# A periodic Pool memset into a new one-column tile, interleaved with the second stretch of row gathers

A Trainium2 kernel in raw Bass, reviewed for correctness before it was run.

## The reference

~~~python
import numpy as np
import jax
import jax.numpy as jnp
def _softmax(x, axis=-1):
    return jax.nn.softmax(x, axis=axis)
def _gelu(x):
    return jax.nn.gelu(x, approximate=True)
def _silu(x):
    return jax.nn.silu(x)
def _sigmoid(x):
    return jax.nn.sigmoid(x)
def _layernorm(x, axis=-1, eps=1e-05):
    m = jnp.mean(x, axis=axis, keepdims=True)
    v = jnp.var(x, axis=axis, keepdims=True)
    return (x - m) / jnp.sqrt(v + eps)
def _scatter_add(tgt, idx, src, axis=0):
    return tgt.at[idx].add(src)
def _segment_sum(src, seg, n):
    return jax.ops.segment_sum(src, seg, n)
kernel_name = 'mk_gps_d1_gnn_r32_65b0d6'
def setup_inputs(seed: int=0):
    np.random.seed(seed)
    _w = jnp.asarray
    def _rec_inputs():
        import jax
        import jax.numpy as jnp
        _gk = jax.random.key(seed)
        x = -0.0002117 + 1 * jax.random.normal(jax.random.fold_in(_gk, 1), (3125, 256), jnp.float32)
        _s = jax.random.randint(jax.random.fold_in(_gk, 2), (25000,), 0, 3125, jnp.int32)
        _d = jax.random.randint(jax.random.fold_in(_gk, 3), (25000,), 0, 3125, jnp.int32)
        _loop = jnp.arange(3125, dtype=jnp.int32)
        src = jnp.concatenate([_s, _d, _loop])
        dst = jnp.concatenate([_d, _s, _loop])
        _o = jnp.argsort(dst, stable=True)
        src = src[_o]
        dst = dst[_o]
        edge_weight = jax.random.uniform(jax.random.fold_in(_gk, 12), (53125,), jnp.float32, 0.0, 1)
        return (x, src, dst, edge_weight)
    x, src, dst, edge_weight = _rec_inputs()
    def _L0_gnn_setup():
        import jax, jax.numpy as jnp
        import numpy as np
        N_NODES = 3125
        N_EDGES = 100000
        D_IN = 256
        D_OUT = 256
        key = jax.random.key(seed)
        k1, k2, k3, k4, k5 = jax.random.split(key, 5)
        X = jax.random.normal(k1, (N_NODES, D_IN), dtype=jnp.float32)
        edge_row = jax.random.randint(k2, (N_EDGES,), 0, N_NODES, dtype=jnp.int32)
        edge_col = jax.random.randint(k3, (N_EDGES,), 0, N_NODES, dtype=jnp.int32)
        edge_val = jax.random.uniform(k4, (N_EDGES,), dtype=jnp.float32)
        W = jax.random.normal(k5, (D_OUT, D_IN), dtype=jnp.float32) * (6.0 / (D_IN + D_OUT)) ** 0.5
        b = jnp.zeros((D_OUT,), dtype=jnp.float32)
        return {'X': X, 'edge_row': edge_row, 'edge_col': edge_col, 'edge_val': edge_val, 'W': W, 'b': b}
    _L0_gnn_all = _L0_gnn_setup()
    _L0_gnn_in = {k: v for k, v in _L0_gnn_all.items() if k in ('W', 'b')}
    del _L0_gnn_all
    def _L0_mix_setup():
        import jax, jax.numpy as jnp
        import numpy as np
        N, F, C, H = (32, 128, 256, 8)
        D = C // H
        EPS_ATTN = 1e-06
        EPS_LN = 1e-05
        def layer_norm(x, g, b):
            mu = jnp.mean(x, axis=-1, keepdims=True)
            var = jnp.var(x, axis=-1, keepdims=True)
            return (x - mu) * jax.lax.rsqrt(var + EPS_LN) * g + b
        key = jax.random.key(seed)
        ks = jax.random.split(key, 8)
        s = 1.0 / np.sqrt(C)
        return {'x': jax.random.normal(ks[0], (N, F, C), jnp.float32), 'Wqkv': jax.random.uniform(ks[1], (3 * C, C), jnp.float32, -s, s), 'ln1_g': jnp.ones((C,), jnp.float32), 'ln1_b': jnp.zeros((C,), jnp.float32), 'W1': jax.random.uniform(ks[2], (C, C), jnp.float32, -s, s), 'b1': jax.random.uniform(ks[3], (C,), jnp.float32, -s, s), 'W2': jax.random.uniform(ks[4], (C, C), jnp.float32, -s, s), 'b2': jax.random.uniform(ks[5], (C,), jnp.float32, -s, s), 'ln2_g': jnp.ones((C,), jnp.float32), 'ln2_b': jnp.zeros((C,), jnp.float32)}
    _L0_mix_all = _L0_mix_setup()
    _L0_mix_in = {k: v for k, v in _L0_mix_all.items() if k in ('Wqkv', 'ln1_g', 'ln1_b', 'W1', 'b1', 'W2', 'b2', 'ln2_g', 'ln2_b')}
    del _L0_mix_all
    def _L0_ffn_setup():
        import math
        import jax, jax.numpy as jnp
        import numpy as np
        CAPACITY_FACTOR = 1.25
        TOP_K = 2
        LN_EPS = 1e-05
        def _layer_norm(x, gamma, beta):
            mu = jnp.mean(x, axis=-1, keepdims=True)
            var = jnp.var(x, axis=-1, keepdims=True)
            return (x - mu) * jax.lax.rsqrt(var + LN_EPS) * gamma + beta
        key = jax.random.key(seed)
        ks = jax.random.split(key, 4)
        B, S, D, F, E = (8, 128, 256, 512, 8)
        x = jax.random.normal(ks[0], (B, S, D), dtype=jnp.float32)
        Wr = jax.random.normal(ks[1], (D, E), dtype=jnp.float32) / np.sqrt(D)
        br = jnp.zeros((E,), jnp.float32)
        W1 = jax.random.normal(ks[2], (E, D, F), dtype=jnp.float32) / np.sqrt(D)
        b1 = jnp.zeros((E, F), jnp.float32)
        W2 = jax.random.normal(ks[3], (E, F, D), dtype=jnp.float32) / np.sqrt(F)
        b2 = jnp.zeros((E, D), jnp.float32)
        gamma = jnp.ones((D,), jnp.float32)
        beta = jnp.zeros((D,), jnp.float32)
        return {'x': x, 'Wr': Wr, 'br': br, 'W1': W1, 'b1': b1, 'W2': W2, 'b2': b2, 'gamma': gamma, 'beta': beta}
    _L0_ffn_all = _L0_ffn_setup()
    _L0_ffn_in = {k: v for k, v in _L0_ffn_all.items() if k in ('Wr', 'br', 'W1', 'b1', 'W2', 'b2', 'gamma', 'beta')}
    del _L0_ffn_all
    return {'x': x, 'src': src, 'dst': dst, 'edge_weight': edge_weight, 'L0_gnn_W': _L0_gnn_in['W'], 'L0_gnn_b': _L0_gnn_in['b'], 'L0_mix_Wqkv': _L0_mix_in['Wqkv'], 'L0_mix_ln1_g': _L0_mix_in['ln1_g'], 'L0_mix_ln1_b': _L0_mix_in['ln1_b'], 'L0_mix_W1': _L0_mix_in['W1'], 'L0_mix_b1': _L0_mix_in['b1'], 'L0_mix_W2': _L0_mix_in['W2'], 'L0_mix_b2': _L0_mix_in['b2'], 'L0_mix_ln2_g': _L0_mix_in['ln2_g'], 'L0_mix_ln2_b': _L0_mix_in['ln2_b'], 'L0_ffn_Wr': _L0_ffn_in['Wr'], 'L0_ffn_br': _L0_ffn_in['br'], 'L0_ffn_W1': _L0_ffn_in['W1'], 'L0_ffn_b1': _L0_ffn_in['b1'], 'L0_ffn_W2': _L0_ffn_in['W2'], 'L0_ffn_b2': _L0_ffn_in['b2'], 'L0_ffn_gamma': _L0_ffn_in['gamma'], 'L0_ffn_beta': _L0_ffn_in['beta']}
def reference(x, src, dst, edge_weight, L0_gnn_W, L0_gnn_b, L0_mix_Wqkv, L0_mix_ln1_g, L0_mix_ln1_b, L0_mix_W1, L0_mix_b1, L0_mix_W2, L0_mix_b2, L0_mix_ln2_g, L0_mix_ln2_b, L0_ffn_Wr, L0_ffn_br, L0_ffn_W1, L0_ffn_b1, L0_ffn_W2, L0_ffn_b2, L0_ffn_gamma, L0_ffn_beta):
    import jax
    import jax.numpy as jnp
    def _L0_gnn_ref(X, edge_row, edge_col, edge_val, W, b):
        import jax, jax.numpy as jnp
        import numpy as np
        N_NODES = 3125
        N_EDGES = 100000
        D_IN = 256
        D_OUT = 256
        msgs = edge_val[:, None] * X[edge_col]
        h = jax.ops.segment_sum(msgs, edge_row, num_segments=N_NODES)
        return h @ W.T + b
    def _L0_mix_ref(x, Wqkv, ln1_g, ln1_b, W1, b1, W2, b2, ln2_g, ln2_b):
        import jax, jax.numpy as jnp
        import numpy as np
        N, F, C, H = (32, 128, 256, 8)
        D = C // H
        EPS_ATTN = 1e-06
        EPS_LN = 1e-05
        def layer_norm(x, g, b):
            mu = jnp.mean(x, axis=-1, keepdims=True)
            var = jnp.var(x, axis=-1, keepdims=True)
            return (x - mu) * jax.lax.rsqrt(var + EPS_LN) * g + b
        n, f, c = x.shape
        qkv = jnp.einsum('nfc,oc->nfo', x, Wqkv)
        q, k, v = jnp.split(qkv, 3, axis=-1)
        q = q.reshape(n, f, H, D)
        k = k.reshape(n, f, H, D)
        v = v.reshape(n, f, H, D)
        q = jax.nn.elu(q) + 1.0
        k = jax.nn.elu(k) + 1.0
        kv = jnp.einsum('nshd,nshm->nhmd', k, v)
        ksum = jnp.sum(k, axis=1)
        z = 1.0 / (jnp.einsum('nlhd,nhd->nlh', q, ksum) + EPS_ATTN)
        t = jnp.einsum('nlhd,nhmd,nlh->nlhm', q, kv, z)
        t = t.reshape(n, f, c)
        x1 = layer_norm(t + x, ln1_g, ln1_b)
        h = jax.nn.gelu(jnp.einsum('nfc,oc->nfo', x1, W1) + b1, approximate=False)
        y = jnp.einsum('nfc,oc->nfo', h, W2) + b2
        return layer_norm(y + x1, ln2_g, ln2_b)
    def _L0_ffn_ref(x, Wr, br, W1, b1, W2, b2, gamma, beta):
        import math
        import jax, jax.numpy as jnp
        import numpy as np
        CAPACITY_FACTOR = 1.25
        TOP_K = 2
        LN_EPS = 1e-05
        def _layer_norm(x, gamma, beta):
            mu = jnp.mean(x, axis=-1, keepdims=True)
            var = jnp.var(x, axis=-1, keepdims=True)
            return (x - mu) * jax.lax.rsqrt(var + LN_EPS) * gamma + beta
        B, S, D = x.shape
        E = Wr.shape[1]
        N = B * S
        K = TOP_K
        logits = jnp.mean(x, axis=1) @ Wr + br
        routing_weights = jax.nn.softmax(logits, axis=-1)
        capacity = float(math.ceil(N * CAPACITY_FACTOR / E))
        expected_loads = routing_weights.sum(axis=0) * (N / B)
        scale = jnp.where(expected_loads > capacity, capacity / expected_loads, 1.0)
        routing_weights = jax.nn.softmax(routing_weights * scale, axis=-1)
        rw_tok = jnp.broadcast_to(routing_weights[:, None, :], (B, S, E)).reshape(N, E)
        top_w, top_i = jax.lax.top_k(rw_tok, K)
        top_w = jax.nn.softmax(top_w, axis=-1)
        xf = x.reshape(N, D)
        h = jax.nn.gelu(jnp.einsum('nd,edf->enf', xf, W1) + b1[:, None, :], approximate=False)
        y = jnp.einsum('enf,efd->end', h, W2) + b2[:, None, :]
        w_dense = jnp.zeros((N, E), x.dtype).at[jnp.arange(N)[:, None], top_i].add(top_w)
        out = jnp.einsum('ne,end->nd', w_dense, y).reshape(B, S, D)
        out = _layer_norm(out + x, gamma, beta)
        return out
    xn = _layernorm(x, axis=-1)
    x = x + _L0_gnn_ref(xn, src, dst, edge_weight, L0_gnn_W, L0_gnn_b) + _L0_mix_ref(xn[None], L0_mix_Wqkv, L0_mix_ln1_g, L0_mix_ln1_b, L0_mix_W1, L0_mix_b1, L0_mix_W2, L0_mix_b2, L0_mix_ln2_g, L0_mix_ln2_b)[0]
    x = x + _L0_ffn_ref(_layernorm(x, axis=-1)[None], L0_ffn_Wr, L0_ffn_br, L0_ffn_W1, L0_ffn_b1, L0_ffn_W2, L0_ffn_b2, L0_ffn_gamma, L0_ffn_beta)[0]
    return x
_drawn_inputs = setup_inputs
def setup_inputs(seed=0):
    import zlib
    import numpy as np
    out = dict(_drawn_inputs(seed))
    spreads = {'L0_gnn_b': (0.0, 0.362),
     'L0_mix_ln1_g': (1.0, 0.2),
     'L0_mix_ln1_b': (0.0, 0.374),
     'L0_mix_ln2_g': (1.0, 0.2),
     'L0_mix_ln2_b': (0.0, 0.389),
     'L0_ffn_br': (0.0, 0.1),
     'L0_ffn_b1': (0.0, 0.8),
     'L0_ffn_b2': (0.0, 0.702),
     'L0_ffn_gamma': (1.0, 0.2),
     'L0_ffn_beta': (0.0, 0.446)}
    factors = {'L0_mix_Wqkv': 8.0, 'L0_mix_b1': 24.791, 'L0_mix_b2': 7.294, 'L0_ffn_Wr': 8.0}
    for name, (base, spread) in spreads.items():
        noise = np.random.default_rng([zlib.crc32(name.encode()), seed]).standard_normal(out[name].shape)
        drawn = base * np.exp(spread * noise) if base else spread * noise
        out[name] = jnp.asarray(drawn.astype(out[name].dtype))
    for name, factor in factors.items():
        out[name] = (out[name] * factor).astype(out[name].dtype)
    return out
~~~

## The kernel before

This version passed the check below.

Parts that the change does not touch are left out, as marked.

~~~python
import concourse.bass as bass
from concourse import mybir
from contextlib import ExitStack, contextmanager
def gps_layer_program(nc, x, row, col, weight, gnn_wT, gnn_b, qkv_wT, ln1_g, ln1_b, mix_w1T, mix_b1,
                      mix_w2T, mix_b2, ln2_g, ln2_b, router_w, router_b, exp_w1, exp_b1, exp_w2, exp_b2,
                      ffn_g, ffn_b, out, xg_dram):
    f32, bf16, i32, u32 = mybir.dt.float32, mybir.dt.bfloat16, mybir.dt.int32, mybir.dt.uint32
    f32r = mybir.dt.float32r
    ALU, ACT, AX = mybir.AluOpType, mybir.ActivationFunctionType, mybir.AxisListType
    P = 128
    N, C = out.shape
    TILES = x.shape[0] // P
    PAIRS = TILES // 2
    LAST = N - (TILES - 1) * P
    H, HD = 8, C // 8
    HH = H // 2
    CC = C // P
    EPS_ATTN, EPS_LN = 1e-6, 1e-5
    NE, FF = exp_w1.shape[0], exp_w1.shape[2]
    FJ = FF // P
    TOPK = 2
    CAPACITY = float(-(-N * 5 // (4 * NE)))
    EK = row.shape[1]
    GC = 13
    NG = EK // GC
    LC = 64
    assert NG * GC == EK and NG % 4 == 0 and TILES + GC + (TILES * (P - 1)) // P <= LC
    GS = 4
    SETS = NG // GS
    CH = GS * GC
    QS4, CQ = SETS // 2, 2 * CH
    assert CQ <= P and CH <= P // 2 and QS4 * TILES <= 512 and 2 * SETS * TILES + 2 * TILES <= 512
    HAND = 6
    HANDS = 3
    RC = HANDS * HAND
    ROUNDS = 2 * PAIRS
    SA = 3
    GA = SA * GS
    COLS_A = -(-(GA * GC * P - TILES * (P - 1)) // P)
    COLS = EK + TILES - 1
    STEPS_A, STEPS_B = 2 * TILES, TILES
    WIDE_A, WIDE_B = GA * STEPS_A, (NG - GA) * STEPS_B
    BIDS = -(-COLS // RC)
    HANDS_A = COLS_A // HAND
    PER = HAND // 2
    PAIRS_A = HANDS_A * PER
    LATER = NG - GA
    assert GA % 4 == 0 and COLS_A % HAND == 0 and COLS % 2 == 0 and COLS <= 512
    assert WIDE_A // 2 <= 512 and WIDE_B <= 512
    VE = P + HH
    NH = TOPK * FJ
    BLK = 2 * P
    UPS = 4
    NBLK = N // BLK
    EARLY = PAIRS // 2
    RIDE, RIDERS = 6, 9
    assert (RIDERS - 1) * RIDE < LAST <= RIDERS * RIDE and RIDERS + 1 < N // BLK
    assert NBLK == PAIRS and NBLK % 2 == 0 and NH == 8
    ctx = ExitStack()
    with ctx:
        def sb(name, shape, dt=f32):
            return scope.enter_context(nc.sbuf_tensor(name, shape, dt))
        def sem(name):
            return ctx.enter_context(nc.semaphore(name))
        scope = ctx
        X = sb("X", [P, TILES * C])
        XN = sb("XN", [P, TILES * C])
        XS = sb("XS", [P, 2, C])
        ST = sb("ST", [P, TILES * 6])
        MV = sb("MV", [P, TILES, 2])
        SD = sb("SD", [P, TILES])
        RS = sb("RS", [P, TILES])
        NM = sb("NM", [P, TILES])
        ROWC = sb("ROWC", [P, 5, C])
        B2R, L2G, L2B, FG, FB = (ROWC[:, n, :] for n in range(5))
        carrier = sb("carrier", [P, 1])
        eps_ln = sb("eps_ln", [P, 1])
        warm = sb("warm", [P, 1])
        ident = sb("ident", [P, P])
        iota = sb("iota", [P, P])
        iota_c = sb("iota_c", [P, COLS])
        ones = sb("ones", [P, P])
        onesb = sb("onesb", [P, P], bf16)
        before_me = sb("before_me", [P, P], bf16)
        zerosb = sb("zerosb", [P, P], bf16)
        zeros = sb("zeros", [P, P])
        RW = sb("RW", [P, CC, NE])
        RB = sb("RB", [1, NE])
        mhalf = sb("mhalf", [P, 1])
        scope = ctx.enter_context(ExitStack())
        until_ffn = scope
        XT = sb("XT", [P, CC, 2, P])
        XGS = sb("XGS", [P, 2, 2, C])
        QKVW = sb("QKVW", [P, CC, 3 * C])
        GW = sb("GW", [P, CC, C])
        L1G = sb("L1G", [P, CC])
        L1B = sb("L1B", [P, CC])
        GNB = sb("GNB", [P, C])
        B1C = sb("B1C", [P, CC])
        iota_i = sb("iota_i", [P, COLS], i32)
        local_p = sb("local_p", [P, 1])
        local_i = sb("local_i", [P, 1], i32)
        hmask = sb("hmask", [P, VE])
        BID = sb("BID", [1, BIDS, -(-RC // 4) * 4], i32)
        VX = sb("VX", [P, 2, CC, VE])
        ARENA = sb("ARENA", [P, 8464])
        def arena(at, *shape):
            n = 1
            for d in shape:
                n *= d
            flat = ARENA[:, at:at + n]
            if len(shape) == 1:
                return flat
            names = "abc"[:len(shape)]
            inner = {k: d for k, d in zip(names[1:], shape[1:])}
            return flat.rearrange(f"p ({' '.join(names)}) -> p {' '.join(names)}", **inner)
        WIDE = WIDE_A + WIDE_B
        EBIGF, EE = arena(0, EK), arena(EK, 2, WIDE)
        LB, DCB = arena(EK + 2 * WIDE, WIDE), arena(EK + 3 * WIDE, WIDE)
        CMP, F01 = arena(EK + 4 * WIDE, 2, COLS), arena(EK + 4 * WIDE + 2 * COLS, 2, SETS, TILES)
        OIB, ASB, LHB = arena(0, 2, GC, P), arena(3328, 2, GC, P), arena(6656, 2, GC, LC)
        RING, SEL = arena(0, RC, C), arena(4608, 2 * HAND, P)
        SW, SLO = arena(6144, COLS), arena(6144 + COLS, COLS)
        SPI, SLI, SIX = (arena(6144 + k * COLS, COLS).bitcast(i32) for k in (2, 3, 4))
        assert EK + 4 * WIDE + 2 * COLS + 2 * SETS * TILES <= 8464 and 6144 + 5 * COLS <= 8464 and RC * C <= 4608
        scope = ctx.enter_context(ExitStack())
        EROW = sb("EROW", [P, EK], i32)
        ECOL = sb("ECOL", [P, EK], i32)
        EW = sb("EW", [P, EK])
        EBI = sb("EBI", [P, EK], i32)
        EBF = sb("EBF", [P, EK], bf16)
        LANE = sb("LANE", [P, EK])
        LCOL = sb("LCOL", [P, EK])
        EPC = sb("EPC", [P, EK])
        ECOLF, EROWF = LCOL, LANE
        SLOT = sb("SLOT", [P, EK])
        SLOTI = EBI
        TMPI = sb("TMPI", [P, EK], i32)
        JMAP = sb("JMAP", [P, NG])
        JPAIR = sb("JPAIR", [P, NG // 2])
        OH = sb("OH", [P, TILES, EK], bf16)
        MT = sb("MT", [P, SETS, TILES, GC], bf16)
        SELJ = sb("SELJ", [P, GS, P], bf16)
        PRD = sb("PRD", [P, 2, TILES, GC])
        LHA = sb("LHA", [P, 2, GC, LC])
        OIA = sb("OIA", [P, 2, GC, P])
        GSW = sb("GSW", [P, GA // 2 + 2, P])
        GSP = sb("GSP", [P, GA // 2 + 2, P])
        OJ = sb("OJ", [P, 2, COLS])
        sort_scope = scope
        scope = ctx.enter_context(ExitStack())
        CNT = sb("CNT", [P, QS4, TILES], bf16)
        TRI = sb("TRI", [P, 6, P], bf16)
        PLACE = sb("PLACE", [P, GS, GC])
        MKF = sb("MKF", [P, GC])
        MK = sb("MK", [P, GC], bf16)
        J1 = sb("J1", [P, GS])
        RS8 = sb("RS8", [P, SETS, TILES])
        F01I = sb("F01I", [P, 2, SETS, TILES], i32)
        TCH = sb("TCH", [P, SETS, TILES])
        LINC = sb("LINC", [P, SETS, TILES])
        LOFF = sb("LOFF", [P, SETS, TILES])
        LREL = sb("LREL", [P, SETS, TILES])
        S0 = sb("S0", [P, SETS, TILES])
        S0I = sb("S0I", [P, SETS, TILES], i32)
        TP = sb("TP", [P, SETS, TILES], bf16)
        DC = sb("DC", [P, SETS, TILES])
        DCA = sb("DCA", [P, SA, TILES])
        DD = sb("DD", [P, SETS - SA, TILES])
        L2 = sb("L2", [P, SA, 2, TILES])
        D2 = sb("D2", [P, SA, 2, TILES])
        CBF = sb("CBF", [P, 1, TILES])
        BW = sb("BW", [P, 1])
        NBI = sb("NBI", [P, 2, TILES], i32)
        NBF = sb("NBF", [P, 2, TILES])
        CBI = sb("CBI", [P, 2, TILES])
        CB = sb("CB", [P, 2, TILES])
        CBD = sb("CBD", [P, 2, TILES])
        CBP = sb("CBP", [P, 2])
        scope.close()
        scope = sort_scope
        ASA = sb("ASA", [P, 2, GC, P])
# ... lines 183 to 186 left out
        QT = sb("QT", [P, CC, TILES * P])
        NK = sb("NK", [P, 2, C])
        EXK = sb("EXK", [P, 2, C])
        KS = sb("KS", [P, 2, C])
        NQ = sb("NQ", [P, CC, 2 * P])
        QR = sb("QR", [P, CC, 2 * P])
        KR = sb("KR", [P, 2, C])
        EQ = sb("EQ", [P, CC, 2 * P])
        KVM = sb("KVM", [P, CC, VE])
        DEN = sb("DEN", [P, 2, H])
        RZ = sb("RZ", [P, 2, H])
        TX = sb("TX", [P, 2, C])
        TN = sb("TN", [P, 2, C])
# ... lines 200 to 204 left out
        HS = sb("HS", [P, CC, 2, P])
# ... lines 206 to 210 left out
        QH = sb("QH", [P, CC, (TILES - 1) * P + RIDERS * RIDE], f32r)
        QL = sb("QL", [P, CC, (TILES - 1) * P + RIDERS * RIDE], f32r)
        MEANR = sb("MEANR", [P, C])
        NMS = sb("NMS", [P, 1])
        MEAN = sb("MEAN", [P, CC])
        R = sb("R", [1, 12, NE])
        RI = sb("RI", [1, NE], u32)
        WB = sb("WB", [P, TOPK])
# ... lines 219 to 223 left out
        HF = sb("HF", [P, UPS, BLK + RIDE])
        Y = sb("Y", [P, 2, C])
        YN = sb("YN", [P, 2, C])
        YO = sb("YO", [P, 2, C])
# ... lines 228 to 237 left out
        HFH = [HFH0, sb("HFH1", [P, NH, BLK + RIDE], f32r)]
        HFL = [HFL0, sb("HFL1", [P, NH, BLK + RIDE], f32r)]
        ENDH = sb("ENDH", [P, NH, RIDERS * RIDE], f32r)
        ENDL = sb("ENDL", [P, NH, RIDERS * RIDE], f32r)
        bank = [ctx.enter_context(nc.psum_tensor(f"bank{n}", [P, 512], f32)) for n in range(8)]
# ... lines 243 to 290 left out
        placed = [sem(f"placed{j}") for j in range(2)]
        lanes_ready = sem("lanes_ready")
        table_done = sem("table_done")
        slots_ready = sem("slots_ready")
        x_biased = sem("x_biased")
        gathered = [sem(f"gathered{h}") for h in range(HANDS)]
        sel_ready = sem("sel_ready")
        chunk_mm = [sem(f"chunk_mm{s}") for s in range(2)]
        x_added = sem("x_added")
        a_tp = sem("a_tp")
        a_xt = sem("a_xt")
        kv_done = [sem(f"kv_done{s}") for s in range(2)]
        nk_ready = sem("nk_ready")
        ek_ready = sem("ek_ready")
        ks_ready = sem("ks_ready")
        kvacc_done = sem("kvacc_done")
        q_done = sem("q_done")
        nq_ready = sem("nq_ready")
        eq_ready = sem("eq_ready")
        qt_ready = sem("qt_ready")
        kv_summed = sem("kv_summed")
        kvm_ready = sem("kvm_ready")
        t_done = sem("t_done")
        var1 = sem("var1")
        sd1 = sem("sd1")
        nm1 = sem("nm1")
        x1_ready = sem("x1_ready")
        x1tp = sem("x1tp")
        x1t = sem("x1t")
        h_done = sem("h_done")
        hs_ready = sem("hs_ready")
        y_done = sem("y_done")
        y_used = sem("y_used")
        var2 = sem("var2")
        sd2 = sem("sd2")
        b_done = sem("b_done")
        f_stats = sem("f_stats")
        f_var = sem("f_var")
        f_sd = sem("f_sd")
        f_rstd = sem("f_rstd")
        f_xn = sem("f_xn")
        f_tp = sem("f_tp")
        f_qh = sem("f_qh")
        f_ql = sem("f_ql")
        nm_summed = sem("nm_summed")
        mean_done = sem("mean_done")
        mean_ready = sem("mean_ready")
        mean_turned = sem("mean_turned")
        mean_col = sem("mean_col")
        logits_done = sem("logits_done")
        r_shift = sem("r_shift")
        r_exp = sem("r_exp")
        topi_ready = sem("topi_ready")
        topw_ready = sem("topw_ready")
        wb_done = sem("wb_done")
        up_in = sem("up_in")
        down_in = sem("down_in")
        b2_in = sem("b2_in")
        fb1_ready = sem("fb1_ready")
        w2_scaled = sem("w2_scaled")
        up_done = sem("up_done")
        gelu_done = sem("gelu_done")
        end_high = sem("end_high")
        end_low = sem("end_low")
        hl_ready = sem("hl_ready")
        down_done = [sem(f"down_done{s}") for s in range(2)]
        y_read = [sem(f"y_read{s}") for s in range(2)]
        w1_split = sem("w1_split")
        b2_ready = sem("b2_ready")
        res_ready = sem("res_ready")
        v3_ready = sem("v3_ready")
        rs3_ready = sem("rs3_ready")
        yo_ready = [sem(f"yo_ready{s}") for s in range(2)]
        out_done = [sem(f"out_done{s}") for s in range(2)]
        WEIGHTS_IN = 16 * 12
        block = ctx.enter_context(nc.Block())
        def tile(t):
            return bass.ds(t * C, C)
        def toks(t, n=P):
            return bass.ds(t * P, n)
        X_PARTS = ((0, TILES // 2), (TILES // 2, TILES))
        BATCHES = ((0, 12), (12, TILES))
        AHEAD = 8
        EL_AFTER, LB_AFTER, ED_AFTER, BID_AFTER = (16, 16, 18), (17, 17, 19), (19, 20, 23), 24
        RANKS_FROM = 12
        EARLY_RANKS = (GA + 4) // 2
        ROOT_AFTER = 7
        W_PS = (NG - 4) * GC
        assert P + W_PS <= 512
        STEP_PAIRS = (PAIRS_A - PER) // LATER
        assert RC // 2 > PAIRS_A - STEP_PAIRS * LATER >= PER
        B_PAIRS = 7
        B_FIRST = COLS // 2 - 12 - B_PAIRS * PAIRS
        def a_at(i):
            return PAIRS_A + (B_FIRST - PAIRS_A) * i // PAIRS
        assert all(a_at(i + 1) - a_at(i) >= 4 for i in range(PAIRS))
        def b_at(i):
            return B_FIRST + B_PAIRS * i
        TURNS = list(range(AHEAD)) + [TILES - 1] + list(range(AHEAD, TILES - 1))
        def place_of(t):
            return TURNS.index(t)
        def turned_tile(t):
            n = place_of(t)
            return bank[n if n < 4 else 6 + n % 2][:, 0:C]
        def rides(b):
            return 1 <= b <= RIDERS
        def width_of(b):
            return BLK + RIDE if rides(b) else BLK
        def block_at(b):
            return b * BLK + RIDE * min(max(b - 1, 0), RIDERS)
        def turned_into(q, t):
            if t < TILES - 1:
                return q[:, :, bass.ds(block_at(t // 2) + t % 2 * P, P)]
            return q[:, :, block_at(1):block_at(RIDERS + 1)].rearrange("p c (b w) -> p c b w", w=BLK + RIDE)[:, :, :, BLK:BLK + RIDE]
        def turned_from(t):
            turned = turned_tile(t).rearrange("p (c n) -> p c n", n=P)
            if t < TILES - 1:
                return turned
            return turned[:, :, 0:RIDERS * RIDE].rearrange("p c (b w) -> p c b w", w=RIDE)
        def batch_of(t):
            return next(n for n, (lo, hi) in enumerate(BATCHES) if lo <= t < hi)
        def with_block(b):
            return [t for t in (AHEAD + 2 * b, AHEAD + 2 * b + 1) if t < TILES - 1]
        iota_ps, ew_ps = bank[4][:, 0:P], bank[4][:, P:P + W_PS]
        def before(G):
            return G - 4 if G < GA else G - 2
        def turn(G):
            return G % 4 if G < GA else G % 2
        def buffer_of(a, b, G):
            return (a if turn(G) < 2 else b)[:, turn(G) % 2, :, :]
        def weighed(G):
            return G // 2 + 1 if G < GA else GA // 2 + G - GA + 1
        def moved(G):
            return 2 * (G // 4) + G % 2 + 1
        def upto(n):
            return STEP_PAIRS * n
        PIECES = ((0, WIDE_A // 2), (WIDE_A // 2, WIDE_A), (WIDE_A, WIDE))
        def piece_bank(n, k):
            return bank[6 + (3 * n + k) % 2]
        def held(G):
            return G // 2 if G < GA else GA // 2 + G // 2 % 2
        def pair_bank(pair):
            return bank[(2 if pair < PAIRS_A else 6) + pair % 2]
        def per_chunk(m, G, n):
            return m[:, G * GC:(G + 1) * GC].rearrange("p (k o) -> p k o", o=1).to_broadcast([P, GC, n])
        def per_row(n):
            return iota_ps[:, 0:n].rearrange("p (o m) -> p o m", o=1).to_broadcast([P, GC, n])
        class Chain:
            def __init__(self, eng, s):
                self.eng, self.s, self.n, self.local = eng, s, 0, 0
            def mark(self, ins):
                ins.then_inc(self.s, 1)
                self.n = self.n + 1
                self.local += 1
            def settle(self):
                self.eng.wait_ge(self.s, self.n)
            def link(self, ins):
                self.mark(ins)
                self.settle()
            @contextmanager
            def loop(self, trips, per, first=0):
                base = self.n
                with self.eng.Fori(first, first + trips) as i:
                    self.n, self.local = i * per + (base - first * per), 0
                    yield i
                    assert self.local == per, (self.local, per)
                self.n = base + trips * per
        @block.sync
        def _(sp):
            sp.dma_start(EROW[:, :], row).then_inc(e_in, 16)
            sp.dma_start(ECOL[:, :], col).then_inc(e_in, 16)
            sp.dma_start(EW[:, :], weight).then_inc(e_in, 16)
            for n, (lo, hi) in enumerate(X_PARTS):
                sp.dma_start(X[:, lo * C:hi * C].rearrange("p (t c) -> p t c", c=C),
                             x[lo * P:hi * P, :].rearrange("(t p) c -> p t c", p=P)).then_inc(x_in[n], 16)
            sp.dma_start(GW[:, :, :], gnn_wT.rearrange("(c p) o -> p c o", p=P)).then_inc(gw_in, 16)
            sp.dma_start(QKVW[:, :, :], qkv_wT.rearrange("(c p) o -> p c o", p=P)).then_inc(w_in, 16)
            sp.dma_start(L1G[:, :], ln1_g).then_inc(w_in, 16)
            sp.dma_start(L1B[:, :], ln1_b).then_inc(w_in, 16)
            for dst, src in ((B2R, mix_b2), (L2G, ln2_g), (L2B, ln2_b),
                             (FG, ffn_g), (FB, ffn_b), (GNB[:, :], gnn_b)):
                sp.dma_start(dst, src.to_broadcast([P, C])).then_inc(w_in, 16)
            sp.dma_start(B1C[:, :], mix_b1).then_inc(w_in, 16)
            sp.dma_start(RW[:, :, :], router_w.rearrange("(c p) o -> p c o", p=P)).then_inc(w_in, 16)
            sp.dma_start(RB[:, :], router_b).then_inc(w_in, 16)
# ... lines 476 to 507 left out
        def _(pool):
# ... lines 509 to 516 left out
                chain.mark(pool.memset(m[:, :], 0.0 if m.name in ("ident", "zeros") else 1.0))
            chain.mark(pool.memset(TRI[:, :, :], 1.0))
            chain.mark(pool.memset(RS8[:, :, :], 1.0))
            chain.mark(pool.memset(eps_ln[:, :], EPS_LN))
            chain.mark(pool.memset(mhalf[:, :], -0.5))
            chain.mark(pool.memset(VX[:, :, :, :], 1.0))
            chain.settle()
            chain.mark(pool.affine_select(out=ident[:, :], in_=ident[:, :], compare_op=ALU.not_equal, fill=1.0,
                                          base=0, pattern=[[-1, P]], channel_multiplier=1))
            chain.mark(pool.affine_select(out=before_me[:, :], in_=before_me[:, :], compare_op=ALU.is_ge, fill=0.0,
                                          base=-1, pattern=[[1, P]], channel_multiplier=-1))
            for base, cm, hs in ((0, 1, -HD), (HD - 1, -1, HD)):
                chain.link(pool.affine_select(out=hmask[:, 0:P].rearrange("p (h d) -> p h d", d=HD),
                                              in_=hmask[:, 0:P].rearrange("p (h d) -> p h d", d=HD),
                                              compare_op=ALU.is_ge, fill=0.0, base=base,
                                              pattern=[[hs, HH], [0, HD]], channel_multiplier=cm))
                chain.link(pool.affine_select(out=hmask[:, P:VE], in_=hmask[:, P:VE],
                                              compare_op=ALU.is_ge, fill=0.0, base=base,
                                              pattern=[[hs, HH]], channel_multiplier=cm))
            chain.mark(pool.memset(RS8[:, :, 0:1], 0.0))
            for h in range(2):
                halves = TRI[:, h, :].rearrange("p (u c) -> p u c", u=2)
                chain.mark(pool.affine_select(out=halves, in_=halves, compare_op=ALU.is_ge, fill=0.0,
                                              base=h * CH - 1, pattern=[[0, 2], [1, P // 2]], channel_multiplier=-1))
                for kind in range(2):
                    for u in range(2):
                        groups = TRI[:, 2 * (kind + 1) + h, u * P // 2:u * P // 2 + CH].rearrange("p (j k) -> p j k", k=GC)
                        chain.mark(pool.affine_select(out=groups, in_=groups, compare_op=ALU.is_ge, fill=0.0,
                                                      base=h * CH + kind * GC - 1, pattern=[[GC, GS], [0, GC]],
                                                      channel_multiplier=-1))
            chain.settle()
            pool.tensor_copy(iota_c[:, :], iota_i[:, :]).then_inc(pool_const, 1)
            def rank_table(n):
                pool.tensor_tensor(MT[:, n, :, :], TP[:, n, :].rearrange("p (b o) -> p b o", o=1).to_broadcast([P, TILES, GC]),
                                   MK[:, :].rearrange("p (o k) -> p o k", o=1).to_broadcast([P, TILES, GC]), ALU.mult).then_inc(m_ready, 1)
            pool.wait_ge(tp_ready, 1)
            for n in range(SETS):
                rank_table(n)
            pool.wait_ge(parts_ready, 1)
            chain.link(pool.tensor_tensor(EPC[:, :], ECOLF[:, :], EROWF[:, :], ALU.add))
            pool.tensor_tensor(EPC[:, :], EPC[:, :], EBIGF[:, :], ALU.add).then_inc(epc_ready, 1)
            pool.wait_ge(dd_ready, 1)
            def spread_rows(n, m, sets, width, lo, hi):
                shape = [P // 2, sets, GS, width]
                first_chunk = PLACE[0:P // 2, :, 0:1].rearrange("p (o j) k -> p o j k", o=1).to_broadcast(shape)
                pool.tensor_tensor(EE[0:P // 2, n, lo:hi].rearrange("p (s j b) -> p s j b", s=sets, j=GS),
                                   m.rearrange("p s (o b) -> p s o b", o=1).to_broadcast(shape),
                                   first_chunk, ALU.mult).then_inc(ee_ready, 1)
            for n, (first, later) in enumerate(((L2, LOFF[0:P // 2, SA:SETS, :]), (D2, DD[0:P // 2, :, :]))):
                spread_rows(n, first[0:P // 2, :, :, :].rearrange("p s h b -> p s (h b)"), SA, STEPS_A, 0, WIDE_A)
                spread_rows(n, later, SETS - SA, STEPS_B, WIDE_A, WIDE)
            pool.wait_ge(w_in, WEIGHTS_IN)
            chain.link(pool.tensor_tensor(L2B, L2B, GNB[:, :], ALU.add))
            for t in range(TILES):
                pool.wait_ge(xn_ready, t + 1)
                pool.tensor_tensor(X[:, tile(t)], X[:, tile(t)], L2B, ALU.add).then_inc(x_biased, 1)
            def group_columns(G):
                pool.wait_ge(lh_ready, G + 1)
                if before(G) >= 0:
                    pool.wait_ge(grp_done, before(G) + 1)
                lh, into = buffer_of(LHA, LHB, G), buffer_of(ASA, ASB, G)
                made = pool.tensor_tensor(into[:, :, LC:2 * LC], lh, per_chunk(EPC, G, LC), ALU.mult)
                if G < GA and G % 2:
                    made = pool.tensor_tensor(into[:, :, 0:LC], lh, per_chunk(EW, G, LC), ALU.mult)
                made.then_inc(ap_ready, 1)
            def gather(c):
                r, at = divmod(c, RC)
                k = at % HAND
                if r and k % 2 == 0:
                    pair = (c - RC) // 2
                    pool.wait_ge(chunk_mm[pair % 2], pair // 2 + 1)
                pool.indirect_dma_start(RING[:, at, :], None, xg_dram,
                                        bass.IndirectOffsetOnAxis(ap=SIX[:, c:c + 1], axis=0)
                                        ).then_inc(gathered[at // HAND], 16)
            pool.wait_ge(epc_ready, 1)
            for G in range(GA + 1):
                group_columns(G)
            pool.wait_ge(slots_ready, 1)
            pool.wait_ge(xg_out[0], 16 * (PAIRS // 2 + 1))
            pool.wait_ge(xg_out[1], 16 * (PAIRS // 2))
            issued = 0
            for n in range(LATER):
                so_far = min(COLS_A, 2 * upto(n + 1) + 8)
                for c in range(issued, so_far):
                    gather(c)
                issued = so_far
                if n + 1 < LATER:
                    group_columns(GA + n + 1)
            for c in range(issued, COLS_A):
                gather(c)
            pool.wait_ge(slots_ready, 2)
            for c in range(COLS_A, COLS):
                gather(c)
            def residuals(t):
                pool.wait_ge(f_tp, place_of(t) + 1)
                pool.tensor_tensor(XN[:, tile(t)], XN[:, tile(t)], B2C[:, :], ALU.add).then_inc(res_ready, 1)
                pool.tensor_tensor(X[:, tile(t)], X[:, tile(t)], FB, ALU.add).then_inc(res_ready, 1)
            def rstd3(n, s):
                pool.wait_ge(v3_ready, n + 1)
                pool.tensor_tensor(RS3[:, s:s + 1], VE3[:, s:s + 1], mhalf[:, :], ALU.pow).then_inc(rs3_ready, 1)
            def collect(b):
                at = slice((b - 1) * RIDE, b * RIDE)
                pool.wait_ge(hl_ready, b * NH + NH)
                pool.tensor_copy(ENDH[:, :, at], HFH[b % 2][:, :, BLK:BLK + RIDE]).then_inc(end_high, 1)
                pool.tensor_copy(ENDL[:, :, at], HFL[b % 2][:, :, BLK:BLK + RIDE]).then_inc(end_low, 1)
            pool.wait_ge(b2_ready, 1)
            pool.wait_ge(mean_done, 1)
            residuals(0)
            residuals(1)
            collect(1)
            for t in range(2, TILES):
                residuals(t)
                rstd3(t - 2, t % 2)
                if t % 2 and rides(t // 2 + 1):
                    collect(t // 2 + 1)
            rstd3(TILES - 2, 1)
            rstd3(TILES - 1, 0)
        @block.scalar
        def _(act):
            act.wait_ge(pool_const, 1)
            act.activation(warm[0:1, 0:1], eps_ln[0:1, 0:1], ACT.Sqrt)
            act.wait_ge(e_in, 48)
            act.activation(ECOLF[:, :], ECOL[:, :], ACT.Copy, scale=float(P))
            act.copy(EROWF[:, :], EROW[:, :])
            act.wait_ge(oh_made, 1)
            act.activation(EBIGF[:, :], EBF[:, :], ACT.Copy, scale=-float(P)).then_inc(parts_ready, 1)
            act.wait_ge(counted, 1)
            act.copy(CNT[0:CQ, :, :], bank[6][0:CQ, 0:QS4 * TILES].rearrange("p (s b) -> p s b", b=TILES)).then_inc(cnt_ready, 1)
            def x_deviations(n):
                lo, hi = X_PARTS[n]
                act.wait_ge(aggr_done, n + 1)
                act.activation(SD[:, lo:hi], MV[:, lo:hi, 1], ACT.Sqrt, bias=eps_ln[:, 0:1]).then_inc(std_ready, 1)
            def normalise(t):
                act.wait_ge(rstd_ready, 1 if t < X_PARTS[1][0] else 2)
                act.activation(XN[:, tile(t)], X[:, tile(t)], ACT.Identity, bias=NM[:, t:t + 1],
                               scale=RS[:, t:t + 1]).then_inc(xn_ready, 1)
            def xg_evacuate(t):
                h, rest = divmod(t, 4)
                q, s = divmod(rest, 2)
                act.wait_ge(g_done[s], t // 2 + 1)
                act.wait_ge(xg_out[q], h * 16)
                act.copy(XGS[:, q, s, :], bank[1 + s][:, 0:C]).then_inc(xg_evac[s], 1)
            def xg_tile(t):
                s = t % 2
                act.wait_ge(tp_done[s], t // 2 + 1)
                act.wait_ge(g_done[s], t // 2)
                act.copy(XT[:, :, s, :], bank[3 * s][:, 0:C].rearrange("p (c n) -> p c n", n=P)).then_inc(xt_ready[s], 1)
                if t >= 2:
                    xg_evacuate(t - 2)
                if t + 2 < TILES:
                    normalise(t + 2)
            x_deviations(0)
            normalise(0)
            normalise(1)
            for t in range(TILES):
                xg_tile(t)
                if t == ROOT_AFTER:
                    x_deviations(1)
                for k, (lo, hi) in enumerate(PIECES):
                    if t == LB_AFTER[k]:
                        act.wait_ge(el_done, k + 1)
                        act.copy(LB[:, lo:hi], piece_bank(0, k)[:, 0:hi - lo]).then_inc(lb_ready, 1)
            xg_evacuate(TILES - 2)
            xg_evacuate(TILES - 1)
            chain = Chain(act, act_step)
            act.wait_ge(lanes_ready, 1)
            def lanes(G):
                if before(G) >= 0:
                    act.wait_ge(grp_done, before(G) + 1)
                into = buffer_of(OIA, OIB, G)
                for k in range(GC):
                    ins = act.activation(into[:, k, :], iota[:, :], ACT.Abs, scale=-1.0, bias=LANE[:, G * GC + k:G * GC + k + 1])
                chain.link(ins)
                act.activation(into, into, ACT.Relu, scale=-1.0, bias=ones[:, 0:1]).then_inc(oi_ready[G % 4], 1)
            def evacuate(G):
                u = G % 2
                act.wait_ge(grp_done, G + 1)
                if G >= GA + 4:
                    act.wait_ge(placed[1], GA // 4 + (G - GA) // 2 - 1)
                act.copy(GSW[u * LC:(u + 1) * LC, held(G), :], bank[turn(G)][0:LC, 0:P])
                act.copy(GSP[u * LC:(u + 1) * LC, held(G), :], bank[turn(G)][LC:2 * LC, 0:P]).then_inc(gs_ready[G // 2 % 2], 1)
            lanes(4)
            for G in range(0, GA, 2):
                evacuate(G)
                evacuate(G + 1)
                if G + 6 < GA:
                    lanes(G + 6)
            for n in range(LATER):
                G = GA + n
# ... lines 706 to 844 left out
        def _(dve):
            chain = Chain(dve, dve_step)
            V = nc.vector
# ... lines 848 to 1028 left out
            def pair_columns(G):
                if G < GA:
                    columns_of(G, G // 2 % 2, 0, COLS_A, G // 4)
                else:
                    columns_of(G, 1, COLS_A, COLS, GA // 4 + (G - GA) // 2)
            def late_columns(m):
                columns_of(2 * m, 0, COLS_A, COLS, GA // 4 + m)
            def table(n, lo, hi):
                at = slice(lo, hi)
# ... lines 1038 to 1105 left out
            column_buckets()
            table(1, 0, COLS_A)
            first_hands(0)
            dve.wait_ge(x_biased, TILES)
            for n in range(LATER):
                G = GA + n
# ... lines 1112 to 1123 left out
                elif n < GA:
                    late_columns(n // 2)
            table(2, COLS_A, COLS)
            columns(upto(LATER - 1), PAIRS_A)
            first_hands(HANDS_A)
# ... lines 1129 to 1386 left out
        def _(pe):
            T = nc.tensor
# ... lines 1389 to 1441 left out
            def rank(g):
                pe.wait_ge(m_ready, 2 * g // GS + 1)
                for s in range(2):
                    G = 2 * g + s
# ... lines 1446 to 1450 left out
            def late_rank(q):
                G = 2 * EARLY_RANKS + q
# ... lines 1453 to 1506 left out
            def place(G):
                if G < GA:
                    place_in(G, G // 2 % 2, 0, COLS_A, G // 4 + 1)
                else:
                    place_in(G, 1, COLS_A, COLS, GA // 4 + (G - GA) // 2 + 1)
            def place_late(m):
                place_in(2 * m, 0, COLS_A, COLS, GA // 4 + m + 1)
            def open_table(lo, hi):
                for n in range(2):
# ... lines 1516 to 1520 left out
            def pairs(lo, hi):
                for pair in range(lo, hi):
# ... lines 1523 to 1533 left out
                    ins.then_inc(chunk_mm[pair % 2], 1)
            open_table(0, COLS_A)
            for n in range(2):
                pe.wait_ge(xg_evac[n], PAIRS + (n == 0))
# ... lines 1538 to 1541 left out
            place(GA - 2)
            close_table(0, COLS_A)
            pe.wait_ge(bid_ready, 1)
            late_rank(0)
            pe.wait_ge(slots_ready, 1)
            open_table(COLS_A, COLS)
            for n in range(LATER):
                G = GA + n
# ... lines 1550 to 1558 left out
            place(NG - 2)
            close_table(COLS_A, COLS)
            pairs(upto(LATER - 1), PAIRS_A)
            pe.wait_ge(w_in, WEIGHTS_IN)
# ... lines 1563 to 1763 left out
def kernel(**inputs):
# ... lines 1765 to 1796 left out
    for name, a in laid.items():
        a = _np.ascontiguousarray(a)
        arrays[f"in_{name}"] = a
        args.append(nc.dram_tensor(f"in_{name}", a.shape, _mybir.dt.from_np(a.dtype), kind="ExternalInput").ap())
    f32 = _mybir.dt.float32
    args.append(nc.dram_tensor("out_0", (n, c), f32, kind="ExternalOutput").ap())
    args.append(nc.dram_tensor("xg_rows", (tiles * 128, c), f32, kind="Internal").ap())
# ... lines 1804 to 1807 left out
~~~

## The change

The Pool queue issues the second stretch of indirect gathers, from `COLS_A` to `COLS`, as one long run of DMA starts. The change puts a tiny engine instruction, a memset of a new `[P, 1]` tile `beat`, in front of every fourth gather (`BREATH = 4`). The run is thereby cut into short bursts and the Pool engine gets a regular pause. `beat` holds no data that anything uses, so the arithmetic of the layer stays the same.

~~~diff
--- before.py
+++ after.py
@@ -73,8 +73,9 @@
         NM = sb("NM", [P, TILES])
         ROWC = sb("ROWC", [P, 5, C])
         B2R, L2G, L2B, FG, FB = (ROWC[:, n, :] for n in range(5))
         carrier = sb("carrier", [P, 1])
+        beat = sb("beat", [P, 1])
         eps_ln = sb("eps_ln", [P, 1])
         warm = sb("warm", [P, 1])
         ident = sb("ident", [P, P])
         iota = sb("iota", [P, P])
@@ -379,8 +380,9 @@
         assert P + W_PS <= 512
         STEP_PAIRS = (PAIRS_A - PER) // LATER
         assert RC // 2 > PAIRS_A - STEP_PAIRS * LATER >= PER
         B_PAIRS = 7
+        BREATH = 4
         B_FIRST = COLS // 2 - 12 - B_PAIRS * PAIRS
         def a_at(i):
             return PAIRS_A + (B_FIRST - PAIRS_A) * i // PAIRS
         assert all(a_at(i + 1) - a_at(i) >= 4 for i in range(PAIRS))
@@ -605,8 +607,10 @@
             for c in range(issued, COLS_A):
                 gather(c)
             pool.wait_ge(slots_ready, 2)
             for c in range(COLS_A, COLS):
+                if (c - COLS_A) % BREATH == 0:
+                    pool.memset(beat[:, :], 0.0)
                 gather(c)
             def residuals(t):
                 pool.wait_ge(f_tp, place_of(t) + 1)
                 pool.tensor_tensor(XN[:, tile(t)], XN[:, tile(t)], B2C[:, :], ALU.add).then_inc(res_ready, 1)
~~~

## The check

The check is the build for the chip, then a run in the instruction-level simulator with its race detector on. The run must end, and the outputs must be finite and agree with the reference within bounds. The ways it can end:

A. it passes
B. a data race: two accesses to the same memory (SBUF, PSUM or DRAM) that nothing orders, a PSUM bank conflict among them
C. a semaphore race: a wait that different increments can meet, or an increment or clear that is not ordered with a wait and can change what the wait sees
D. deadlock or hang: instructions wait on each other for ever, whether the build finds the cycle, the simulator stops, or the run times out
E. NaN or inf turns up in an output or on the way
F. wrong values: finite, but they differ from the reference by more than the check allows
G. a read of memory that was never written or still holds another tile's data, or an access out of bounds
H. the build refuses the kernel: no space, an operand or instruction that the hardware rules do not allow, or a check of the builder such as low-precision accumulation
I. the chip stops the program with an error

## The review, before the run

**Size of the change.** EK = 416, NG = 32, GA = 12 and TILES = 25. `COLS_A` is ceil((12·13·128 − 25·127)/128) = 132 and `COLS` is 416 + 24 = 440. The loop runs 308 times and issues 77 memsets, at offsets 0, 4, …, 304.

**Least trusted place: `pool.memset(beat[:, :], 0.0)` against itself.** All 77 memsets write the same 128 words, and none carries `then_inc`. Four gathers stand between neighbours.

The waits inside `gather` are on `chunk_mm[pair % 2]` for `pair = (c - RC) // 2`, with RC = 18. They concern gathers issued 18 columns earlier, so they do not prove that the previous memset has finished. Only Pool program order separates adjacent memsets.

- This is write after write, on one engine, over identical partitions. The Trainium skill's GPSIMD Engine Reference gives each Q7 core its own 16 partitions and warns about reading what a different core wrote. Here core k rewrites only its own 16 partitions, and nothing reads them.
- The value is always 0.0, so no order could change the contents.
- The older code relies on Pool finishing in order. In `group_columns`, for odd G below GA, the first `tensor_tensor` carries no increment and only the second does, yet PE reads both halves.
- The same-engine waits in view (`chain.link` on `hmask` and `EPC`, and in `lanes`) all guard a read of what was just written. None guards a pure overwrite with no reader.
- No line shown proves that the race detector accepts an unwaited overwrite on one engine. This is the one suspicion that stays partly open.

**Other engines on `beat`.** It is a new name, and the diff adds no other access. Taking a fresh tile and not `carrier` avoids meeting whatever uses `carrier`. `beat` is allocated in the outermost scope, so it cannot share bytes with `ARENA` or a scope that closes. Safe.

**Semaphore counts.** The memset increments nothing. `chain` on Pool is not marked, so its totals stay as they were. `gathered[at // HAND]` still gets 16 per gather, and the `chunk_mm` thresholds use `c`, which is unchanged. An uncounted engine instruction has a precedent in `act.activation(warm[0:1, 0:1], …)`. Safe.

**Deadlock.** The memset waits on nothing and stands before the wait in `gather`. It adds no edge to the loop of ring slot, gather, matmul and `chunk_mm`. `slots_ready` ≥ 2 is still awaited once before the loop. Safe.

**Ring reuse.** The guard is `if r and k % 2 == 0`. The odd column of a pair relies on the wait made by the even one just before it. `COLS_A` = 132 is even and BREATH is even, so a memset always falls before an even column and never splits a pair. It would be harmless if it did. Safe.

**Port contention.** The Trainium skill's SBUF page says that Pool and Vector share a port pair by an exclusive lock. That costs time and does not affect order or values.

**Uninitialised reads.** `beat` is never read. Safe.

**Shape, dtype, engine rules.** A `[P, 1]` fp32 SBUF memset on Pool has the same form as `pool.memset(eps_ln[:, :], EPS_LN)`. There is no PSUM operand. Safe.

**Space.** The tile adds 4 bytes per partition, perhaps rounded up, to every later scope. The left-out allocations prevent an exact total, so a small chance of overflow remains. Later addresses move by the same small amount, and every fp32 or bf16 operand keeps its element alignment.

**Numerics.** No data path changes.

**Timing.** The pauses delay gathers a little. Consumers wait on `gathered`, so the order they require holds whatever the delay.

Chances: A 66%, B 27%, C 1%, D 1%, E 0.5%, F 1%, G 0.5%, H 2.5%, I 0.5%.

Forecast: A.

## The result

The version failed with a data race.

~~~text
RaceCondition: Single-core race (core 0)
WRITE(beat) without proper synchronization with prior op WRITE(beat) which is Pool instruction #249, but this WRITE is only synchronized with Pool instructions through #238.
Prior Instruction I-870 :  PL Memset wait:S[slots_ready]>=2 out=[dt.float32@beat_set:[[1, 128], [1, 1]]] mode=Const constant=0 
Current Instruction I-885 :  PL Memset out=[dt.float32@beat_set:[[1, 128], [1, 1]]] mode=Const constant=0 
~~~

## The repair

A later version passed the same check. Against the failing version:

~~~diff
--- before.py
+++ after.py
@@ -68,19 +68,19 @@
         XS = sb("XS", [P, 2, C])
         ST = sb("ST", [P, TILES * 6])
         MV = sb("MV", [P, TILES, 2])
         SD = sb("SD", [P, TILES])
         RS = sb("RS", [P, TILES])
         NM = sb("NM", [P, TILES])
         ROWC = sb("ROWC", [P, 5, C])
         B2R, L2G, L2B, FG, FB = (ROWC[:, n, :] for n in range(5))
         carrier = sb("carrier", [P, 1])
-        beat = sb("beat", [P, 1])
+        beat = sb("beat", [P, COLS // 4])
         eps_ln = sb("eps_ln", [P, 1])
         warm = sb("warm", [P, 1])
         ident = sb("ident", [P, P])
         iota = sb("iota", [P, P])
         iota_c = sb("iota_c", [P, COLS])
         ones = sb("ones", [P, P])
         onesb = sb("onesb", [P, P], bf16)
         before_me = sb("before_me", [P, P], bf16)
         zerosb = sb("zerosb", [P, P], bf16)
@@ -603,19 +603,19 @@
                     gather(c)
                 issued = so_far
                 if n + 1 < LATER:
                     group_columns(GA + n + 1)
             for c in range(issued, COLS_A):
                 gather(c)
             pool.wait_ge(slots_ready, 2)
             for c in range(COLS_A, COLS):
                 if (c - COLS_A) % BREATH == 0:
-                    pool.memset(beat[:, :], 0.0)
+                    pool.memset(beat[:, c // 4:c // 4 + 1], 0.0)
                 gather(c)
             def residuals(t):
                 pool.wait_ge(f_tp, place_of(t) + 1)
                 pool.tensor_tensor(XN[:, tile(t)], XN[:, tile(t)], B2C[:, :], ALU.add).then_inc(res_ready, 1)
                 pool.tensor_tensor(X[:, tile(t)], X[:, tile(t)], FB, ALU.add).then_inc(res_ready, 1)
             def rstd3(n, s):
                 pool.wait_ge(v3_ready, n + 1)
                 pool.tensor_tensor(RS3[:, s:s + 1], VE3[:, s:s + 1], mhalf[:, :], ALU.pow).then_inc(rs3_ready, 1)
             def collect(b):
~~~

## Which parts matter

Each of these was run through the same check:

- only the part of the repair at lines 77 to 77 (from `beat = sb("beat", [P, 1])`) of the failing version: failed with a data race, as before
- only the part of the repair at lines 612 to 612 (from `pool.memset(beat[:, :], 0.0)`) of the failing version: was refused by the build ("IndexError: slice (Some(33), Some(34), None) for dimension 1 is out of range [0, 1] for [128, 1] /   line 1808, in kernel: gps_layer_program(nc, *args) /   line 509, in gps_layer_program: @block.gpsimd")

## Why

**The fault.** The change adds one tile, `beat = sb("beat", [P, 1])`, and writes all of it on every fourth trip with `pool.memset(beat[:, :], 0.0)`. With `COLS_A` = 132 and `COLS` = 440 that is 77 memsets, at c = 132, 136, …, 436, all on the same bytes. None carries an increment, and no wait that Pool executes between two neighbours refers to the earlier one.

**How the message comes about.** The prior instruction carries `wait:S[slots_ready]>=2`. In the code `pool.wait_ge(slots_ready, 2)` stands directly before the loop, so this is the first memset, at c = 132. The current instruction is a later memset with no wait of its own. The first one that can collide is at c = 136, although the message does not print the trip.

Between c = 132 and c = 136 Pool issues gathers 132 to 135 and executes two waits inside `gather`:

- At c = 132, `at` = 6 and k = 0, so pair = (132 − 18)/2 = 57, and the wait is `chunk_mm[1]` ≥ 29.
- At c = 134, k = 2 and pair = 58, and the wait is `chunk_mm[0]` ≥ 30.

Pairs 57 and 58 are the matmuls that consumed columns 114 to 117. Those columns were gathered before the loop began, so these waits can only vouch for Pool work older than the first memset. That agrees with the report: the earlier memset is Pool #249, and the current one is synchronized only through #238.

The spacing explains why this is not a matter of luck. A gather waits for the matmul of the column RC = 18 places back, while neighbouring memsets stand 4 columns apart. No `chunk_mm` wait between two neighbours reaches back to the earlier memset.

The detector did not take Pool program order as ordering between these two writes. Its message asks for synchronization that covers the earlier instruction.

**The repair.** `beat` becomes `[P, COLS // 4]`, which is 110 columns, and each memset writes `beat[:, c // 4:c // 4 + 1]`. For c = 132 to 436 in steps of 4 the index runs from 33 to 109. These are 77 different columns, all in range.

No two memsets now share a byte, so the pair of accesses that needed ordering is gone. This removes the conflict itself and does not merely hide it. Neighbouring memsets still have no wait that orders them, but that no longer matters.

**Which lines matter.** The part runs show that both are needed.

- The wider tile alone fails with a data race, as before, because `beat[:, :]` still covers every column each time.
- The indexed memset alone is refused by the build: slice 33 to 34 is outside `[0, 1]`. That also confirms that the first memset falls at c // 4 = 33.

`BREATH` and the `gather` calls are unchanged by the repair.

**What is not settled.** Marking each memset and waiting on the mark, as `chain.link` does, should also order the writes, at the price of a wait per memset; not run. Whether a later gather's completion would count as covering an earlier memset is not shown either. Nothing above shows whether the pauses help the speed.

## On a chip

Only the checker objects, as far as the evidence goes: every write puts the same 0.0 in the same place, and no line shown reads `beat`, so no order can change a result. This rests on the code; the Trainium skill's GPSIMD Engine Reference also says each Q7 core works on its own 16 partitions and gives a stale read across cores as the hazard, which does not arise here.

## The review in hindsight

The review named the cause and put it first, as `pool.memset(beat[:, :], 0.0)` against itself, but then chose A and gave B 27%.

The step that went wrong is "None guards a pure overwrite with no reader", offered as a sign that such overwrites need no wait. The code shows a counterexample on Pool. `chain.mark(pool.memset(RS8[:, :, :], 1.0))` is followed by `chain.settle()`, and only later comes `chain.mark(pool.memset(RS8[:, :, 0:1], 0.0))`. That is an overwrite on one engine with no reader shown between, and a wait stands between the two writes.

The second weak step is the precedent drawn from `group_columns`. There the later of two Pool instructions raises `ap_ready`, for a waiter in lines left out. Since that version passed, an increment seems able to cover earlier Pool work for a waiter. It says nothing of a second Pool write that waits on nothing.

The argument that "The value is always 0.0" concerns results, whereas the check asks whether anything orders the two accesses. The review had already found that the waits in `gather` lie 18 columns back and "do not prove that the previous memset has finished". That finding pointed to B.

## What to carry to other kernels

When a change adds an instruction that writes a scratch tile inside a loop, compare each write with the previous trip's write to the same bytes, even on one engine and even when nothing reads the tile. Look for a wait that covers the earlier write; program order did not satisfy the race detector here, and equal values did not help. If there is no such wait, as here on Pool, add a wait or an explicit drain, or give each trip its own column and change the tile's size and the index together.
